# A change to a kernel

A Trainium2 kernel in raw Bass. Each change is traced through the code before it is run; then its result is given, and at the end why.

## The inputs

From the reference program:

~~~python
kernel_name = 'mk_flamingo_gated_d1_seqx_r8_a1e227'
~~~

The reference program's inputs, by name, type and shape:

~~~text
x: float32 [16, 128, 128]
ctx_1024: float32 [16, 128, 128]
mask_Bx1xSxS2_ik0: int32 [16, 1, 128, 128]
g_xattn: float32 [1]
g_ffn: float32 [1]
L0_xattn_w_q: float32 [128, 128]
L0_xattn_b_q: float32 [128]
L0_xattn_w_k: float32 [128, 128]
L0_xattn_b_k: float32 [128]
L0_xattn_w_v: float32 [128, 128]
L0_xattn_b_v: float32 [128]
L0_xattn_w_out: float32 [128, 128]
L0_xattn_b_out: float32 [128]
L0_ffn_gate_w: float32 [8, 128]
L0_ffn_gate_b: float32 [8]
L0_ffn_w1: float32 [8, 128, 176]
L0_ffn_b1: float32 [8, 176]
L0_ffn_w3: float32 [8, 128, 176]
L0_ffn_b3: float32 [8, 176]
L0_ffn_w2: float32 [8, 176, 128]
L0_ffn_b2: float32 [8, 128]
L0_ffn_sw1: float32 [128, 176]
L0_ffn_sb1: float32 [176]
L0_ffn_sw3: float32 [128, 176]
L0_ffn_sb3: float32 [176]
L0_ffn_sw2: float32 [176, 128]
L0_ffn_sb2: float32 [128]
~~~

## The kernel

This version passes the check below. Parts that the changes do not touch are left out, as marked.

~~~python
from contextlib import ExitStack
import concourse.bass as bass
from concourse import mybir
F32 = mybir.dt.float32
F32R = mybir.dt.float32r
BF16 = mybir.dt.bfloat16
I32 = mybir.dt.int32
ALU = mybir.AluOpType
ACT = mybir.ActivationFunctionType
AX = mybir.AxisListType
P = 128
B = 16
D = 128
H = 16
DK = D // H
E = 8
HID = 176
ROWS = (E + 1) * HID
TILES = -(-ROWS // P)
BIAS_ROW = 64
CHUNK = 512
CHUNKS = B * P // CHUNK
G = 4
TERMS = 6 * DK
C_ROW = 96
PARTS = 3
RING = 4
WSLICE = TILES * P // B
LAG = 3
AHEAD = 12
EARLY = 12
EPS = 1e-5
MASKED = -(2.0 ** 60)
QSCALE = float(DK) ** -0.5
BF16_ONES = 1.0 + 0x3F80 / 2.0 ** 23
def build(nc, xc, mk, wqkvo, cols, rows, gate_w, ident, spread, experts, expert_cols, out):
    scratch = nc.dram_tensor("parts_scratch", (RING, 10 * DK, H * P), BF16, kind="Internal").ap()
    with ExitStack() as ctx:
        def sb(name, shape, dt=F32):
            return ctx.enter_context(nc.sbuf_tensor(name, shape, dt))
        def sem(name):
            return ctx.enter_context(nc.semaphore(name))
        def sems(name, n):
            return [sem(f"{name}{k}") for k in range(n)]
        bank = [ctx.enter_context(nc.psum_tensor(f"bank{k}", [P, 512], F32)) for k in range(8)]
# ... lines 46 to 109 left out
        weight_t = sb("weight_t", [P, B * P], BF16)
# ... lines 111 to 124 left out
        s_ident = sem("s_ident")
# ... lines 126 to 129 left out
        s_weight_zero = sem("s_weight_zero")
# ... lines 131 to 203 left out
        N_FIRST, N_CONST = 16 * 3, 16 * 3
        ROUTE_STEPS = 24
        def number(b):
            return 4 * b[0] + b[1]
        def place(b, n=RING):
            return b[1] % n
        def used(b, n=RING):
            return b[0] * (4 // n) + b[1] // n
        def after(b, n):
            return (b[0], b[1] + n)
        def exists(b):
            return not isinstance(b[0], int) or number(b) >= 0
        def need(eng, s, value):
            if not isinstance(value, int) or value > 0:
                eng.wait_ge(s, value)
        def apart(eng):
            eng.sem_inc(s_apart, 1)
        def in_bank_pair(m):
            return m % 2
        def twin(m):
            return m % 2 if m < TILES - 1 else 2
        def deep(m):
            return m % 4 if m < TILES - 1 else 4
        def before(c, m, where):
            back = next(d for d in range(1, 2 * TILES) if d == 5 or where((m - d) % TILES) == where(m))
            return TILES * c + m - back + 1
        def walk_tiles(eng, stage, late=None, lag=0, finish=None, finish_at=0, beside=None):
            def step(c, m, c_before):
                if m < TILES:
                    stage(c, m)
                if late is not None and m - lag < TILES:
                    if m >= lag:
                        late(c, m - lag)
                    elif c_before is not None:
                        late(c_before, m - lag + TILES)
                if finish is not None:
                    if m == TILES + finish_at:
                        finish(c)
                    elif m == finish_at and c_before is not None:
                        finish(c_before)
            for m in range(AHEAD):
                step(0, m, None)
                beside(m)
            with eng.Fori(0, CHUNKS - 1) as c:
                for m in range(AHEAD, TILES):
                    step(c, m, c)
                for m in range(AHEAD):
                    step(c + 1, m, c)
            for m in range(AHEAD, TILES + AHEAD):
                step(CHUNKS - 1, m, CHUNKS - 2)
        block = ctx.enter_context(nc.Block())
        @block.sync
        def _(sp):
            def load(b):
                need(sp, s_xbias, number(b) - RING + 1)
                need(sp, s_mask, number(b) - RING + 1)
                need(sp, s_qkv, number(b) - RING + 1)
                sp.dma_start(xin[:, place(b), :], xc[number(b)]).then_inc(s_loaded[place(b)], 16)
                sp.dma_start(mask_in[:, place(b), :], mk[number(b)]).then_inc(s_loaded[place(b)], 16)
            def store_parts(b):
                sp.wait_ge(s_parts, number(b) + 1)
                apart(sp)
                need(sp, s_stack[place(b)], 48 * used(b))
                sp.dma_start(scratch[place(b), 0:2 * PARTS * DK].rearrange("(n d) (h t) -> (d h) n t", d=DK, h=H),
                             qk_parts[:, place(b, 2)]).then_inc(s_scratch[place(b, 2)], 16)
            def fill_stacks(b):
                sp.wait_ge(s_scratch[place(b, 2)], 16 * used(b, 2) + 16)
                row = 0
                for n in (3, 2, 1):
                    apart_qk = (2 * PARTS - n) * DK
                    src = scratch[place(b), 0:2 * apart_qk].rearrange("(w r) x -> r w x", w=2)[0:n * DK]
                    sp.dma_start(stack[row:row + n * DK, place(b)].rearrange("r w h t -> r w (h t)"), src)\
                        .then_inc(s_stack[place(b)], 16)
                    row += n * DK
            def fill_max_rows(b):
                sp.wait_ge(s_c_t_sb, number(b) + 1)
                sp.dma_start(stack[C_ROW:C_ROW + PARTS, place(b), 0], max_t[:, place(b, 2), :])\
                    .then_inc(s_c_row[place(b)], 16)
            def load_weights(b):
                need(sp, s_wlo, number(b) - 1)
                apart(sp)
                c = bass.ds(number(b) * WSLICE, WSLICE)
                sp.dma_start(we_in[:, place(b, 2)], experts[:, :, c]).then_inc(s_experts[place(b, 2)], 16)
# ... lines 287 to 294 left out
            sp.dma_start(spread_sb[:], spread).then_inc(s_spread_in, 16)
            def padded(n):
                sp.wait_ge(s_pad_q, 2 * n)
                sp.wait_ge(s_pad_k, 3 * n)
            store_parts((0, 0))
            padded(1)
            fill_stacks((0, 0))
            store_parts((0, 1))
            padded(2)
            fill_stacks((0, 1))
            fill_max_rows((0, 0))
            store_parts((0, 2))
            load_weights((0, 0))
            padded(RING)
            def step(s, nxt=True, new=True, stack2=True, more=True):
                if more:
                    load(after(s, 4))
                if stack2:
                    fill_stacks(after(s, 2))
                if nxt:
                    fill_max_rows(after(s, 1))
                    load_weights(after(s, 1))
                if new:
                    store_parts(after(s, 3))
            with sp.Fori(0, 3) as i:
                for j in range(4):
                    step((i, j))
            step((3, 0), more=False)
            step((3, 1), more=False, new=False)
            step((3, 2), more=False, new=False, stack2=False)
            with sp.Fori(0, CHUNKS) as c:
                sp.wait_ge(s_result, c + 1)
# ... lines 327 to 331 left out
        def _(pool):
            def pad_k(n):
                for m, (a, b, value) in enumerate(((32, 64, 0.0), (64, 96, 0.0), (96, 128, BF16_ONES))):
                    pool.memset(stack[a:b, n, 1].rearrange("p h t -> p (h t)").bitcast(F32), value).then_inc(s_pad_k, 1)
                    pool.wait_ge(s_pad_k, 3 * n + m + 1)
# ... lines 337 to 341 left out
            def scale1(b):
                pool.wait_ge(s_stat1, number(b) + 1)
                apart(pool)
                pool.tensor_scalar(var1[:], mv1[:, place(b, 2), 1:2], EPS, None, ALU.add).then_inc(s_var1, 1)
                pool.wait_ge(s_var1, number(b) + 1)
                need(pool, s_xn, number(b) - 1)
                k = slice(place(b, 2), place(b, 2) + 1)
                apart(pool)
                pool.tensor_tensor(rstd1[:, k], var1[:], half[:], ALU.pow).then_inc(s_rstd1, 1)
                pool.wait_ge(s_rstd1, number(b) + 1)
                apart(pool)
                pool.tensor_scalar(shift1[:, k], mv1[:, place(b, 2), 0:1], rstd1[:, k], -1.0,
                                   ALU.mult, ALU.mult).then_inc(s_shift1, 1)
            def bias_x(b):
                need(pool, s_x1, number(b) - RING + 1)
                pool.tensor_tensor(x_bias[:, place(b), :], xin[:, place(b), 0:D], bo_gated[:], ALU.add)\
                    .then_inc(s_xbias, 1)
            def cut_max(b):
                pool.wait_ge(s_max, 4 * number(b) + 4)
                need(pool, s_c_t, number(b))
                m = neg_max[:, place(b, 2), :]
                apart(pool)
                pool.tensor_copy(max_parts[:, 0:H], m).then_inc(s_c1, 1)
                pool.wait_ge(s_c1, number(b) + 1)
                pool.tensor_tensor(max_rest[:], m, max_parts[:, 0:H], ALU.subtract).then_inc(s_crest, 1)
                pool.wait_ge(s_crest, number(b) + 1)
                apart(pool)
                pool.tensor_copy(max_parts[:, H:2 * H], max_rest[:]).then_inc(s_c2, 1)
                pool.wait_ge(s_c2, number(b) + 1)
                pool.tensor_tensor(max_parts[:, 2 * H:3 * H], max_rest[:], max_parts[:, H:2 * H], ALU.subtract)\
                    .then_inc(s_c, 1)
            def scale2(b):
                pool.wait_ge(s_stat2, number(b) + 1)
                need(pool, s_xn2, number(b))
                apart(pool)
                pool.tensor_scalar(var2[:], mv2[:, 1:2], EPS, None, ALU.add).then_inc(s_var2, 1)
                pool.wait_ge(s_var2, number(b) + 1)
                pool.tensor_tensor(rstd2[:], var2[:], half[:], ALU.pow).then_inc(s_rstd2, 1)
            def slice_of(b):
                return bass.ds(number(b) * WSLICE, WSLICE)
            def weights_hi(b):
                pool.wait_ge(s_experts[place(b, 2)], 16 * used(b, 2) + 16)
                apart(pool)
                pool.tensor_copy(we_hi[:, :, slice_of(b)], we_in[:, place(b, 2)]).then_inc(s_whi, 1)
            def weights_lo(b):
                pool.wait_ge(s_whi, number(b) + 1)
                pool.tensor_tensor(we_lo[:, :, slice_of(b)], we_in[:, place(b, 2)], we_hi[:, :, slice_of(b)],
                                   ALU.subtract).then_inc(s_wlo, 1)
            def x_lo_part(b):
                pool.wait_ge(s_xhi, number(b) + 1)
                c = bass.ds(number(b) * P, P)
                pool.tensor_tensor(x_lo[:, c], xn2_t[:], x_hi[:, c], ALU.subtract).then_inc(s_xlo, 1)
            scale1((0, 0))
            pool.wait_ge(s_first, N_FIRST)
            pool.tensor_scalar(bq_scaled[:], cols_sb[:, 0:1], QSCALE, None, ALU.mult).then_inc(s_bq, 1)
            pool.wait_ge(s_bq, 1)
            pad_k(0)
            scale1((0, 1))
            pool.tensor_copy(ident_bf[:], ident_sb[:]).then_inc(s_ident, 1)
            pool.wait_ge(s_ident, 1)
            pad_k(1)
            scale1((0, 2))
            pool.wait_ge(s_shift1, 3)
            pad_k(2)
            pad_k(3)
            pool.memset(weight_t[:], 0.0).then_inc(s_weight_zero, 1)
            cut_max((0, 0))
            pool.wait_ge(s_tanh, 1)
            pool.wait_ge(s_const, N_CONST)
            pool.tensor_scalar(bo_gated[:], rows_sb[:, 0:D], tanh_g[:, 0:1], None, ALU.mult).then_inc(s_bo, 1)
            pool.wait_ge(s_bo, 1)
            for j in range(3):
                bias_x((0, j))
            def step(s, prev=True, nxt=True, new=True):
                if new:
                    scale1(after(s, 3))
                weights_hi(s)
                if nxt:
                    cut_max(after(s, 1))
                if prev:
                    scale2(after(s, -1))
                if new:
                    bias_x(after(s, 3))
                weights_lo(s)
                if prev:
                    x_lo_part(after(s, -1))
            step((0, 0), prev=False)
            with pool.Fori(0, 3) as i:
                for j in range(1, 5):
                    step((i, j))
            step((3, 1), new=False)
            step((3, 2), new=False)
            step((3, 3), new=False, nxt=False)
            def cut_hidden(c, m):
                n = TILES * c + m
                pool.wait_ge(s_hid_hi, n + 1)
                need(pool, s_layer2, before(c, m, deep))
                pool.tensor_tensor(hid_lo[:, deep(m)], hid[:, twin(m)], hid_hi[:, deep(m)], ALU.subtract)\
                    .then_inc(s_hid_lo, 1)
            def beside(m):
                if m == 2:
                    scale2((3, 3))
                if m == 4:
                    x_lo_part((3, 3))
            walk_tiles(pool, cut_hidden, beside=beside)
        @block.scalar
        def _(act_e):
            def normalise(b):
                act_e.wait_ge(s_shift1, number(b) + 1)
                need(act_e, s_xn_t, number(b) - 1)
                k = slice(place(b, 2), place(b, 2) + 1)
                act_e.activation(xn[:, place(b, 2), :], xin[:, place(b), 0:D], ACT.Identity, bias=shift1[:, k],
                                 scale=rstd1[:, k]).then_inc(s_xn, 1)
            def copy_xn_t(b):
                act_e.wait_ge(s_xn_t, number(b) + 1)
                need(act_e, s_qkv, number(b))
                act_e.activation(xn_t[:], in_bank[:, 384:512], ACT.Copy).then_inc(s_xn_t_sb, 1)
            def copy_qk(b):
                act_e.wait_ge(s_qkv, number(b) + 1)
                need(act_e, s_rest1, number(b))
                act_e.activation(qk[:, 0:P], in_bank[:, 0:P], ACT.Identity, bias=bq_scaled[:, 0:1],
                                 scale=QSCALE).then_inc(s_qk_sb, 1)
                act_e.activation(qk[:, P:2 * P], in_bank[:, P:2 * P], ACT.Identity, bias=cols_sb[:, 1:2])\
                    .then_inc(s_qk_sb, 1)
            def copy_v(b):
                need(act_e, s_value, 4 * number(b) - 4 * (RING - 1))
                act_e.activation(v_one[:, place(b), :, 0:DK],
                                 in_bank[:, 256:384].rearrange("p (h d) -> p h d", d=DK), ACT.Copy)\
                    .then_inc(s_v_sb, 1)
            def copy_max_t(b):
                act_e.wait_ge(s_c_t, number(b) + 1)
                o = after(b, -2)
                if exists(o):
                    act_e.wait_ge(s_c_row[place(o)], 16 * used(o) + 16)
                act_e.activation(max_t[:, place(b, 2), :], turn_bank[0:PARTS * H, 0:P // 2].bitcast(BF16), ACT.Copy)\
                    .then_inc(s_c_t_sb, 1)
            def exp(b, g):
                act_e.wait_ge(s_shifted, 4 * number(b) + g + 1)
                need(act_e, s_value, 4 * number(b) + g - 3)
                act_e.activation(probs[:, g, :], prob_bank[g % 2][:, :], ACT.Exp).then_inc(s_exp, 1)
            def copy_values(b):
                act_e.wait_ge(s_value, 4 * number(b) + 4)
                need(act_e, s_value_t, number(b))
                act_e.activation(values[:], value_bank[:, :], ACT.Copy).then_inc(s_value_sb, 1)
            def copy_attn_t(b):
                act_e.wait_ge(s_attn_t, number(b) + 1)
                need(act_e, s_proj, number(b))
                act_e.activation(attn_t[:], out_bank[:, 0:P], ACT.Identity, bias=cols_sb[:, 2:3])\
                    .then_inc(s_attn_t_sb, 1)
            def copy_xn2_t(b):
                act_e.wait_ge(s_xn2_t, number(b) + 1)
                need(act_e, s_logit, number(b))
                need(act_e, s_xlo, number(b))
                act_e.activation(xn2_t[:], out_bank[:, 0:P], ACT.Copy).then_inc(s_xn2_t_sb, 1)
                act_e.activation(x_hi[:, bass.ds(number(b) * P, P)], out_bank[:, 0:P], ACT.Copy).then_inc(s_xhi, 1)
            def copy_logits(b):
                act_e.wait_ge(s_logit, number(b) + 1)
                act_e.activation(logits[:, bass.ds(number(b), 1), :].rearrange("p n e -> p (n e)"),
                                 out_bank[:, 0:E], ACT.Copy).then_inc(s_logit_sb, 1)
            normalise((0, 0))
            copy_xn_t((0, 0))
            act_e.wait_ge(s_bq, 1)
            copy_qk((0, 0))
            act_e.wait_ge(s_pad_v, 2)
            copy_v((0, 0))
            act_e.activation(tanh_g[:], cols_sb[:, 3:5], ACT.Tanh).then_inc(s_tanh, 1)
            normalise((0, 1))
            copy_xn_t((0, 1))
            copy_qk((0, 1))
            copy_v((0, 1))
            normalise((0, 2))
            act_e.wait_ge(s_spread_in, 16)
            act_e.activation(spread_bf[:], spread_sb[:], ACT.Copy).then_inc(s_spread_bf, 1)
            copy_xn_t((0, 2))
            copy_max_t((0, 0))
            copy_qk((0, 2))
            copy_v((0, 2))
            def route_exp(group):
                n = slice(0, EARLY) if group == 0 else slice(EARLY, B)
                act_e.wait_ge(s_route, ROUTE_STEPS * group + 2)
                act_e.activation(r_a[:, n], r_a[:, n], ACT.Exp).then_inc(s_route_exp, 1)
            def copy_weights(count, first, entries, turned):
                act_e.wait_ge(s_weight_t, count)
                act_e.wait_ge(s_weight_zero, 1)
                act_e.activation(weight_t[0:PARTS * (E + 1), first * P:(first + entries) * P],
                                 turned[0:PARTS * (E + 1), 0:entries * P // 2].bitcast(BF16), ACT.Copy)\
                    .then_inc(s_weight_sb, 1)
            def step(s, prev=True, nxt=True, new=True):
                if prev:
                    copy_values(after(s, -1))
                if new:
                    normalise(after(s, 3))
                    copy_xn_t(after(s, 3))
                if prev:
                    copy_attn_t(after(s, -1))
                exp(s, 0)
                exp(s, 1)
                if new:
                    copy_qk(after(s, 3))
                    copy_v(after(s, 3))
                exp(s, 2)
                if nxt:
                    copy_max_t(after(s, 1))
                exp(s, 3)
                if prev:
                    copy_xn2_t(after(s, -1))
                    copy_logits(after(s, -1))
            step((0, 0), prev=False)
            with act_e.Fori(0, 3) as i:
                for j in range(1, 5):
                    step((i, j))
            step((3, 1), new=False)
            route_exp(0)
            step((3, 2), new=False)
            step((3, 3), new=False, nxt=False)
            copy_weights(1, 0, 8, score_bank[0])
            copy_weights(2, 8, 4, score_bank[1])
            copy_values((3, 3))
            act_e.wait_ge(s_const, N_CONST)
            def copy_z3(c, m):
                act_e.wait_ge(s_z3, TILES * c + m + 1)
                need(act_e, s_z, before(c, m, twin))
                act_e.activation(z3[:, twin(m)], z3_bank[in_bank_pair(m)][:, :], ACT.Identity,
                                 bias=ecols_sb[:, 1, m:m + 1]).then_inc(s_z3_sb, 1)
            def silu(c, m):
                act_e.wait_ge(s_z, TILES * c + m + 1)
                need(act_e, s_hid, before(c, m, twin))
                act_e.activation(act[:, twin(m)], z[:, twin(m)], ACT.Silu).then_inc(s_act, 1)
            def copy_y(c):
                act_e.wait_ge(s_layer2, TILES * c + TILES)
                act_e.activation(y_t[:], y_bank[:, :], ACT.Copy, scale=tanh_g[:, 1:2]).then_inc(s_y_sb, 1)
            def beside(m):
                if m == 1:
                    copy_attn_t((3, 3))
                if m == 3:
                    copy_xn2_t((3, 3))
                if m == 4:
                    copy_logits((3, 3))
                if m == 5:
                    route_exp(1)
                if m == AHEAD - 1:
                    copy_weights(3, EARLY, 4, yt_bank)
            walk_tiles(act_e, copy_z3, silu, 1, copy_y, LAG, beside)
        @block.vector
        def _(dve):
            def stats1(b):
                dve.wait_ge(s_loaded[place(b)], 32 * used(b) + 32)
                need(dve, s_stat1, number(b))
                dve.bn_stats(bn1[:], xin[:, place(b), 0:D]).then_inc(s_bn1, 1)
                dve.wait_ge(s_bn1, number(b) + 1)
                need(dve, s_shift1, number(b) - 1)
                apart(dve)
                dve.bn_aggr(mv1[:, place(b, 2), :], bn1[:]).then_inc(s_stat1, 1)
            def add_of_mask(b):
                dve.wait_ge(s_loaded[place(b)], 32 * used(b) + 32)
                need(dve, s_shifted, 4 * number(b) - 4 * (RING - 1))
                apart(dve)
                dve.tensor_scalar(mask_add[:, place(b), :], mask_in[:, place(b), :], 0.0, MASKED,
                                  ALU.is_equal, ALU.mult).then_inc(s_mask, 1)
            def part(b, i):
                return qk_parts[:, place(b, 2), i:2 * PARTS - i:2 * PARTS - 1 - 2 * i]
            qk_pair = qk[:].rearrange("p (w t) -> p w t", w=2)
            rest_pair = qk_rest[:].rearrange("p (w t) -> p w t", w=2)
            def cut1(b):
                dve.wait_ge(s_qk_sb, 2 * number(b) + 2)
                need(dve, s_scratch[place(b, 2)], 16 * used(b, 2))
                dve.tensor_copy(part(b, 0), qk_pair).then_inc(s_part1, 1)
            def cut2(b):
                dve.wait_ge(s_part1, number(b) + 1)
                dve.tensor_tensor(rest_pair, qk_pair, part(b, 0), ALU.subtract).then_inc(s_rest1, 1)
            def cut3(b):
                dve.wait_ge(s_rest1, number(b) + 1)
                dve.tensor_copy(part(b, 1), rest_pair).then_inc(s_part2, 1)
            def cut4(b):
                dve.wait_ge(s_part2, number(b) + 1)
                dve.tensor_tensor(part(b, 2), rest_pair, part(b, 1), ALU.subtract).then_inc(s_parts, 1)
            def cut_qk(b):
                for cut in (cut1, cut2, cut3, cut4):
                    cut(b)
            def row_max(b, g):
                dve.wait_ge(s_score, 4 * number(b) + g + 1)
                if g == 0:
                    need(dve, s_c, number(b) - 1)
                dve.tensor_reduce(neg_max[:, place(b, 2), G * g:G * g + G],
                                  score_bank[g % 2][:, :].rearrange("p (h k) -> p h k", h=G), AX.X, ALU.max,
                                  negate=True).then_inc(s_max, 1)
            def divide(b):
                dve.wait_ge(s_value_t, number(b) + 1)
                t = turn_bank[:, :].rearrange("p (h c) -> p h c", c=32)
                dve.reciprocal(recip[:].rearrange("p (h c) -> p h c", c=1), t[:, :, DK:DK + 1]).then_inc(s_recip, 1)
                dve.wait_ge(s_recip, number(b) + 1)
                need(dve, s_attn_t, number(b))
                dve.tensor_tensor(attn[:].rearrange("p (h d) -> p h d", d=DK), t[:, :, 0:DK],
                                  recip[:].rearrange("p (h c) -> p h c", c=1).broadcast_to([P, H, DK]),
                                  ALU.mult).then_inc(s_attn, 1)
            def residual(b):
                dve.wait_ge(s_proj, number(b) + 1)
                dve.wait_ge(s_xbias, number(b) + 1)
                x1_b = x1[:, bass.ds(number(b), 1), :].rearrange("p n d -> p (n d)")
                dve.scalar_tensor_tensor(x1_b, out_bank[:, 0:D], tanh_g[:, 0:1], x_bias[:, place(b), :],
                                         ALU.mult, ALU.add).then_inc(s_x1, 1)
                dve.wait_ge(s_x1, number(b) + 1)
                apart(dve)
                dve.bn_stats(bn2[:], x1_b).then_inc(s_bn2, 1)
            def stats2(b):
                dve.wait_ge(s_bn2, number(b) + 1)
                need(dve, s_xn2, number(b))
                apart(dve)
                dve.bn_aggr(mv2[:], bn2[:]).then_inc(s_stat2, 1)
            def normalise2(b):
                dve.wait_ge(s_rstd2, number(b) + 1)
                need(dve, s_xn2_t, number(b))
                dve.tensor_scalar(xn2[:], x1[:, bass.ds(number(b), 1), :].rearrange("p n d -> p (n d)"),
                                  mv2[:, 0:1], rstd2[:], ALU.subtract, ALU.mult).then_inc(s_xn2, 1)
            def pad_q(n):
                for a, b in ((32, 64), (64, 128)):
                    dve.memset(stack[a:b, n, 0].rearrange("p h t -> p (h t)").bitcast(F32), 0.0).then_inc(s_pad_q, 1)
            pad_q(0)
            stats1((0, 0))
            add_of_mask((0, 0))
            pad_q(1)
            stats1((0, 1))
            cut_qk((0, 0))
            add_of_mask((0, 1))
            stats1((0, 2))
            pad_q(2)
            cut_qk((0, 1))
            add_of_mask((0, 2))
            pad_q(3)
            for g in range(4):
                row_max((0, 0), g)
            cut_qk((0, 2))
            chain = 0
            def then(ins):
                nonlocal chain
                chain += 1
                ins.then_inc(s_route, 1)
                dve.wait_ge(s_route, chain)
            def entries(group):
                return slice(0, EARLY) if group == 0 else slice(EARLY, B)
            def col(t, group):
                n = entries(group)
                return t[:, n].rearrange("p (n c) -> p n c", c=1).broadcast_to([P, n.stop - n.start, E])
            def row(t, group):
                n = entries(group)
                return t.rearrange("p (n e) -> p n e", n=1).broadcast_to([P, n.stop - n.start, E])
            def route_shift(group):
                n = entries(group)
                dve.wait_ge(s_logit_sb, n.stop)
                then(dve.tensor_reduce(r_max[:, n], logits[:, n], AX.X, ALU.max))
                then(dve.tensor_tensor(r_a[:, n], logits[:, n], col(r_max, group), ALU.subtract))
            def route_score(group):
                n = entries(group)
                dve.wait_ge(s_const, N_CONST)
                dve.wait_ge(s_route_exp, group + 1)
                then(dve.tensor_reduce(r_sum[:, n], r_a[:, n], AX.X, ALU.add))
                then(dve.reciprocal(r_sum[:, n], r_sum[:, n]))
                then(dve.tensor_tensor(r_score[:, n], r_a[:, n], col(r_sum, group), ALU.mult))
                then(dve.tensor_tensor(r_bias[:, n], r_score[:, n], row(rows_sb[:, D:D + E], group), ALU.add))
            def route_pick(group, k):
                n = entries(group)
                then(dve.tensor_reduce(r_max[:, n], r_bias[:, n], AX.X, ALU.max))
                then(dve.tensor_tensor(r_pick[:, n], r_bias[:, n], col(r_max, group), ALU.is_equal))
                then(dve.tensor_tensor(r_pick[:, n], r_pick[:, n], row(rows_sb[:, D + E:D + 2 * E], group), ALU.mult))
                then(dve.tensor_reduce(r_max[:, n], r_pick[:, n], AX.X, ALU.max))
                then(dve.tensor_tensor(r_sel[:, k, n], r_pick[:, n], col(r_max, group), ALU.is_equal))
                if k == 0:
                    then(dve.scalar_tensor_tensor(r_bias[:, n], r_sel[:, 0, n], -3e38, r_bias[:, n],
                                                  ALU.mult, ALU.add))
            def route_weights(group):
                n = entries(group)
                then(dve.tensor_tensor(r_pick[:, n], r_sel[:, 0, n], r_sel[:, 1, n], ALU.add))
                then(dve.memset(weight[:, n, E:E + 1], 1.0))
                then(dve.tensor_tensor(weight[:, n, 0:E], r_score[:, n], r_pick[:, n], ALU.mult))
            def route_cut(group):
                n = entries(group)
                then(dve.tensor_copy(weight_parts[:, n, 0], weight[:, n]))
                then(dve.tensor_tensor(weight_rest[:, n], weight[:, n], weight_parts[:, n, 0], ALU.subtract))
                then(dve.tensor_copy(weight_parts[:, n, 1], weight_rest[:, n]))
                then(dve.tensor_tensor(weight_parts[:, n, 2], weight_rest[:, n], weight_parts[:, n, 1], ALU.subtract))
            def step(s, prev=True, nxt=True, new=True, route=False):
                p, n, w = after(s, -1), after(s, 1), after(s, 3)
                if new:
                    stats1(w)
                if nxt:
                    row_max(n, 0)
                    row_max(n, 1)
                if prev:
                    divide(p)
                if nxt:
                    row_max(n, 2)
                    row_max(n, 3)
                if new:
                    add_of_mask(w)
                if route:
                    route_shift(0)
                if prev:
                    residual(p)
                    stats2(p)
                if new:
                    cut1(w)
                    cut2(w)
                if prev:
                    normalise2(p)
                if new:
                    cut3(w)
                    cut4(w)
            dve.wait_ge(s_tanh, 1)
            step((0, 0), prev=False)
            with dve.Fori(0, 3) as i:
                for j in range(1, 5):
                    step((i, j))
            step((3, 1), new=False, route=True)
            route_score(0)
            route_pick(0, 0)
            step((3, 2), new=False)
            route_pick(0, 1)
            route_weights(0)
            route_cut(0)
            assert chain == ROUTE_STEPS
            step((3, 3), new=False, nxt=False)
            def gate(c, m):
                n = TILES * c + m
                dve.wait_ge(s_z1, n + 1)
                dve.wait_ge(s_z3_sb, n + 1)
                need(dve, s_act, before(c, m, twin))
                dve.scalar_tensor_tensor(z[:, twin(m)], z1_bank[in_bank_pair(m)][:, :], ecols_sb[:, 0, m:m + 1],
                                         z3[:, twin(m)], ALU.add, ALU.mult).then_inc(s_z, 1)
            def weigh(c, m):
                n = TILES * c + m
# ... lines 772 to 776 left out
                dve.wait_ge(s_hid, n + 1)
                need(dve, s_layer2, before(c, m, deep))
                dve.tensor_copy(hid_hi[:, deep(m)], hid[:, twin(m)]).then_inc(s_hid_hi, 1)
            def finish(c):
                dve.wait_ge(s_y_t, c + 1)
                x1_c = x1[:, bass.ds(4 * c, 4), :].rearrange("p n d -> p (n d)")
                dve.tensor_tensor(x1_c, yt_bank[:, :], x1_c, ALU.add).then_inc(s_result, 1)
            def beside(m):
                if m == 1:
                    divide((3, 3))
                if m == 2:
                    residual((3, 3))
                    stats2((3, 3))
                if m == 3:
                    normalise2((3, 3))
                if m == 5:
                    route_shift(1)
                if m == 6:
                    route_score(1)
                if m in (7, 8):
                    route_pick(1, m - 7)
                if m == 9:
                    route_weights(1)
                if m == 10:
                    route_cut(1)
            walk_tiles(dve, gate, weigh, 1, finish, LAG + 2, beside)
        @block.tensor
        def _(pe):
            def turn_xn(b):
                pe.wait_ge(s_xn, number(b) + 1)
                need(pe, s_v_sb, number(b))
                pe.transpose(in_bank[:, 384:512], xn[:, place(b, 2), :], ident_sb[:]).then_inc(s_xn_t, 1)
            def project_in(b):
                pe.wait_ge(s_xn_t_sb, number(b) + 1)
                ctx_t = xin[:, place(b), D:2 * D]
                pe.matmul(in_bank[:, 0:P], w_sb[:, 0:D], xn_t[:], start=True, stop=True)
                pe.matmul(in_bank[:, P:2 * P], w_sb[:, D:2 * D], ctx_t, start=True, stop=True)
                pe.matmul(in_bank[:, 2 * P:3 * P], ctx_t, w_sb[:, 2 * D:3 * D], start=True, stop=True)\
                    .then_inc(s_qkv, 1)
            def scores(b, g):
                if g == 0:
                    pe.wait_ge(s_stack[place(b)], 48 * used(b) + 48)
                    pe.wait_ge(s_mask, number(b) + 1)
                need(pe, s_max, 4 * number(b) + g - 1)
                o = score_bank[g % 2]
                for n in range(G):
                    pe.matmul(o[:, n * P:(n + 1) * P], stack[0:C_ROW, place(b), 0, G * g + n, :],
                              stack[0:C_ROW, place(b), 1, G * g + n, :], start=n == 0, stop=False,
                              skip_group_check=True)
                pe.matmul(o[:, :].rearrange("p (n k) -> p n k", n=G), ident_bf[:],
                          mask_add[:, place(b), 0:P].rearrange("p (n k) -> p n k", n=1).broadcast_to([P, G, P]),
                          start=False, stop=True, skip_group_check=True).then_inc(s_score, 1)
            def shifted(b, g):
                if g == 0:
                    pe.wait_ge(s_c_row[place(b)], 16 * used(b) + 16)
                need(pe, s_exp, 4 * number(b) + g - 1)
                o = prob_bank[g % 2]
                for n in range(G):
                    pe.matmul(o[:, n * P:(n + 1) * P], stack[:, place(b), 1, G * g + n, :],
                              stack[:, place(b), 0, G * g + n, :], start=n == 0, stop=False,
                              skip_group_check=True)
                pe.matmul(o[:, :].rearrange("p (n k) -> p n k", n=G), ident_bf[:],
                          mask_add[:, place(b), P:2 * P].rearrange("p (n k) -> p n k", n=1).broadcast_to([P, G, P]),
                          start=False, stop=True, skip_group_check=True).then_inc(s_shifted, 1)
            def weigh_values(b, g):
                pe.wait_ge(s_exp, 4 * number(b) + g + 1)
                if g == 0:
                    pe.wait_ge(s_v_sb, number(b) + 1)
                    need(pe, s_value_sb, number(b))
                for n in range(G):
                    mm = pe.matmul(value_bank[32 * n:32 * n + 32, g * P:(g + 1) * P], v_one[:, place(b), G * g + n, :],
                                   probs[:, g, n * P:(n + 1) * P], start=True, stop=True)
                mm.then_inc(s_value, 1)
            def turn_values(b):
                pe.wait_ge(s_value_sb, number(b) + 1)
                pe.wait_ge(s_c_t_sb, number(b) + 2 if not isinstance(b[0], int) else min(number(b) + 2, B))
                for g in range(4):
                    t = pe.transpose(turn_bank[:, g * P:(g + 1) * P], values[:, g * P:(g + 1) * P], ident_sb[:])
                t.then_inc(s_value_t, 1)
            def turn_attn(b):
                pe.wait_ge(s_attn, number(b) + 1)
                need(pe, s_logit_sb, number(b))
                pe.transpose(out_bank[:, 0:P], attn[:], ident_sb[:]).then_inc(s_attn_t, 1)
            def project_out(b):
                pe.wait_ge(s_attn_t_sb, number(b) + 1)
                pe.matmul(out_bank[:, 0:P], attn_t[:], w_sb[:, 3 * D:4 * D], start=True, stop=True)\
                    .then_inc(s_proj, 1)
            def turn_max(b):
                pe.wait_ge(s_c, number(b) + 1)
                need(pe, s_attn, number(b) - 1)
                apart(pe)
                pe.transpose(turn_bank[0:PARTS * H, 0:P // 2].bitcast(BF16), max_parts[:], ident_bf[:]).then_inc(s_c_t, 1)
            def turn_xn2(b):
                pe.wait_ge(s_xn2, number(b) + 1)
                pe.transpose(out_bank[:, 0:P], xn2[:], ident_sb[:]).then_inc(s_xn2_t, 1)
            def route(b):
                pe.wait_ge(s_xhi, number(b) + 1)
                pe.matmul(out_bank[:, 0:E], xn2_t[:], gate_sb[:], start=True, stop=True).then_inc(s_logit, 1)
            pe.wait_ge(s_first, N_FIRST)
            turn_xn((0, 0))
            project_in((0, 0))
            turn_xn((0, 1))
            project_in((0, 1))
            pe.wait_ge(s_ident, 1)
            for g in range(4):
                scores((0, 0), g)
            turn_xn((0, 2))
            turn_max((0, 0))
            project_in((0, 2))
            pe.wait_ge(s_const, N_CONST)
            def step(s, prev=True, nxt=True, new=True):
                p, n, w = after(s, -1), after(s, 1), after(s, 3)
                if nxt:
                    scores(n, 0)
                    scores(n, 1)
                else:
                    shifted(s, 0)
                    shifted(s, 1)
                if prev:
                    turn_values(p)
                if nxt:
                    scores(n, 2)
                    scores(n, 3)
                if new:
                    turn_xn(w)
                if prev:
                    turn_attn(p)
                if nxt:
                    shifted(s, 0)
                    shifted(s, 1)
                if prev:
                    project_out(p)
                if new:
                    project_in(w)
                weigh_values(s, 0)
                shifted(s, 2)
                if nxt:
                    turn_max(n)
                weigh_values(s, 1)
                shifted(s, 3)
                weigh_values(s, 2)
                if prev:
                    turn_xn2(p)
                weigh_values(s, 3)
                if prev:
                    route(p)
            step((0, 0), prev=False)
            with pe.Fori(0, 3) as i:
                for j in range(1, 5):
                    step((i, j))
            step((3, 1), new=False)
            step((3, 2), new=False)
            step((3, 3), new=False, nxt=False)
            def turn_weights(first, entries, into):
                for t in range(entries):
                    tr = pe.transpose(into[0:PARTS * (E + 1), 64 * t:64 * t + 64].bitcast(BF16),
                                      weight_parts[:, first + t].rearrange("p i e -> p (i e)"), ident_bf[:])
                tr.then_inc(s_weight_t, 1)
            pe.wait_ge(s_route, ROUTE_STEPS)
            turn_weights(0, 8, score_bank[0])
            turn_weights(8, 4, score_bank[1])
            pe.wait_ge(s_spread_bf, 1)
            pe.wait_ge(s_wlo, 13)
            pe.wait_ge(s_xlo, EARLY)
            pe.wait_ge(s_exp, 4 * B)
            pe.wait_ge(s_v_sb, B)
            pe.wait_ge(s_weight_sb, 2)
            def layer1(c, m):
                cols_m = slice(m * P, (m + 1) * P)
                tok = bass.ds(c * CHUNK, CHUNK)
                k = in_bank_pair(m)
                for w, o, done, read in ((1, z3_bank[k], s_z3, s_z3_sb), (0, z1_bank[k], s_z1, s_z)):
                    need(pe, read, before(c, m, in_bank_pair))
                    pe.matmul(o[:, :], we_hi[:, w, cols_m], x_hi[:, tok], start=True, stop=False)
                    pe.matmul(o[:, :], we_hi[:, w, cols_m], x_lo[:, tok], start=False, stop=False)
                    pe.matmul(o[:, :], we_lo[:, w, cols_m], x_hi[:, tok], start=False, stop=True).then_inc(done, 1)
                need(pe, s_hid, before(c, m, in_bank_pair))
                pe.matmul(spread_bank[k][:, :], spread_bf[:, cols_m], weight_t[:, tok],
                          start=True, stop=True).then_inc(s_spread, 1)
            def layer2(c, m):
                n = TILES * c + m
# ... lines 958 to 963 left out
                pe.matmul(y_bank[:, :], we_hi[:, 2, cols_m], hid_lo[:, deep(m)], start=False, stop=m == TILES - 1)\
                    .then_inc(s_layer2, 1)
            def turn_y(c):
                pe.wait_ge(s_y_sb, c + 1)
                for t in range(CHUNK // P):
                    tr = pe.transpose(yt_bank[:, t * P:(t + 1) * P], y_t[:, t * P:(t + 1) * P], ident_sb[:])
                tr.then_inc(s_y_t, 1)
            def beside(m):
                if m == 0:
                    turn_values((3, 3))
                if m == 1:
                    turn_attn((3, 3))
                if m == 2:
                    project_out((3, 3))
                if m == 3:
                    turn_xn2((3, 3))
                if m == 4:
                    route((3, 3))
                if m == 9:
                    pe.wait_ge(s_wlo, B)
                if m == AHEAD - 1:
                    pe.wait_ge(s_route, 2 * ROUTE_STEPS)
                    turn_weights(EARLY, 4, yt_bank)
                    pe.wait_ge(s_weight_sb, 3)
                    pe.wait_ge(s_xlo, B)
            walk_tiles(pe, layer1, layer2, LAG, turn_y, LAG + 1, beside)
def kernel(**inputs):
    import numpy as np
# ... lines 992 to 998 left out
    def all_rows(routed, shared, first):
        a = np.concatenate([routed, shared[None]], 0)
        a = np.moveaxis(a, 0, first).reshape(*([D] if first else []), ROWS)
        return np.pad(a, [(0, 0)] * (a.ndim - 1) + [(0, TILES * P - ROWS)])
    w1 = all_rows(f["L0_ffn_w1"], f["L0_ffn_sw1"], 1)
# ... lines 1004 to 1006 left out
    bias = (TILES - 1) * P + BIAS_ROW
    w2[bias:bias + E + 1] = np.concatenate([f["L0_ffn_b2"], f["L0_ffn_sb2"][None]])
    w2 = w2.reshape(TILES, P, D).transpose(1, 0, 2).reshape(P, TILES * D)
    is_bias = np.zeros(TILES * P, np.float32)
# ... lines 1011 to 1017 left out
    def everywhere(*rows):
        return np.broadcast_to(np.concatenate(rows)[None], (P, sum(map(len, rows))))
# ... lines 1020 to 1033 left out
    aps = {name: nc.dram_tensor(name, a.shape, mybir.dt.from_np(a.dtype), kind="ExternalInput").ap()
           for name, a in arrays.items()}
    out = nc.dram_tensor("out", (B * P, D), F32, kind="ExternalOutput").ap()
# ... lines 1037 to 1040 left out
~~~

## The check

Each version is built for the chip and then run in the instruction-level simulator with its race detector on. The run must end, and the outputs must be finite and agree with the reference within bounds. A version can fail by a data race, a semaphore race, a deadlock, NaN or inf, wrong values, a read of memory that it has not written, or a refusal by the build. The simulator fills memory that was never written with NaN and refuses most reads of bytes that still belong to an earlier tile.

## Change 1, to the kernel above

~~~diff
--- before.py
+++ after.py
@@ -231,6 +231,8 @@
             def step(c, m, c_before):
                 if m < TILES:
                     stage(c, m)
+                if c_before is None:
+                    beside(m)
                 if late is not None and m - lag < TILES:
                     if m >= lag:
                         late(c, m - lag)
@@ -243,7 +245,6 @@
                         finish(c_before)
             for m in range(AHEAD):
                 step(0, m, None)
-                beside(m)
             with eng.Fori(0, CHUNKS - 1) as c:
                 for m in range(AHEAD, TILES):
                     step(c, m, c)
@@ -301,9 +302,9 @@
             fill_stacks((0, 0))
             store_parts((0, 1))
             padded(2)
+            store_parts((0, 2))
             fill_stacks((0, 1))
             fill_max_rows((0, 0))
-            store_parts((0, 2))
             load_weights((0, 0))
             padded(RING)
             def step(s, nxt=True, new=True, stack2=True, more=True):
@@ -398,13 +399,11 @@
             pad_k(0)
             scale1((0, 1))
             pool.tensor_copy(ident_bf[:], ident_sb[:]).then_inc(s_ident, 1)
-            pool.wait_ge(s_ident, 1)
-            pad_k(1)
             scale1((0, 2))
             pool.wait_ge(s_shift1, 3)
+            pad_k(1)
             pad_k(2)
             pad_k(3)
-            pool.memset(weight_t[:], 0.0).then_inc(s_weight_zero, 1)
             cut_max((0, 0))
             pool.wait_ge(s_tanh, 1)
             pool.wait_ge(s_const, N_CONST)
@@ -412,6 +411,7 @@
             pool.wait_ge(s_bo, 1)
             for j in range(3):
                 bias_x((0, j))
+            pool.memset(weight_t[:], 0.0).then_inc(s_weight_zero, 1)
             def step(s, prev=True, nxt=True, new=True):
                 if new:
                     scale1(after(s, 3))
@@ -439,9 +439,9 @@
                 pool.tensor_tensor(hid_lo[:, deep(m)], hid[:, twin(m)], hid_hi[:, deep(m)], ALU.subtract)\
                     .then_inc(s_hid_lo, 1)
             def beside(m):
+                if m == 0:
+                    scale2((3, 3))
                 if m == 2:
-                    scale2((3, 3))
-                if m == 4:
                     x_lo_part((3, 3))
             walk_tiles(pool, cut_hidden, beside=beside)
         @block.scalar
@@ -510,12 +510,12 @@
             copy_qk((0, 1))
             copy_v((0, 1))
             normalise((0, 2))
+            copy_xn_t((0, 2))
+            copy_qk((0, 2))
+            copy_v((0, 2))
             act_e.wait_ge(s_spread_in, 16)
             act_e.activation(spread_bf[:], spread_sb[:], ACT.Copy).then_inc(s_spread_bf, 1)
-            copy_xn_t((0, 2))
             copy_max_t((0, 0))
-            copy_qk((0, 2))
-            copy_v((0, 2))
             def route_exp(group):
                 n = slice(0, EARLY) if group == 0 else slice(EARLY, B)
                 act_e.wait_ge(s_route, ROUTE_STEPS * group + 2)
@@ -553,10 +553,17 @@
             step((3, 1), new=False)
             route_exp(0)
             step((3, 2), new=False)
-            step((3, 3), new=False, nxt=False)
+            copy_values((3, 2))
+            exp((3, 3), 0)
+            exp((3, 3), 1)
+            copy_attn_t((3, 2))
+            exp((3, 3), 2)
+            exp((3, 3), 3)
             copy_weights(1, 0, 8, score_bank[0])
+            copy_values((3, 3))
             copy_weights(2, 8, 4, score_bank[1])
-            copy_values((3, 3))
+            copy_xn2_t((3, 2))
+            copy_logits((3, 2))
             act_e.wait_ge(s_const, N_CONST)
             def copy_z3(c, m):
                 act_e.wait_ge(s_z3, TILES * c + m + 1)
@@ -571,13 +578,13 @@
                 act_e.wait_ge(s_layer2, TILES * c + TILES)
                 act_e.activation(y_t[:], y_bank[:, :], ACT.Copy, scale=tanh_g[:, 1:2]).then_inc(s_y_sb, 1)
             def beside(m):
-                if m == 1:
+                if m == 0:
                     copy_attn_t((3, 3))
+                if m == 2:
+                    copy_xn2_t((3, 3))
                 if m == 3:
-                    copy_xn2_t((3, 3))
+                    copy_logits((3, 3))
                 if m == 4:
-                    copy_logits((3, 3))
-                if m == 5:
                     route_exp(1)
                 if m == AHEAD - 1:
                     copy_weights(3, EARLY, 4, yt_bank)
@@ -661,16 +668,16 @@
             add_of_mask((0, 0))
             pad_q(1)
             stats1((0, 1))
+            pad_q(2)
             cut_qk((0, 0))
             add_of_mask((0, 1))
             stats1((0, 2))
-            pad_q(2)
+            pad_q(3)
             cut_qk((0, 1))
             add_of_mask((0, 2))
-            pad_q(3)
+            cut_qk((0, 2))
             for g in range(4):
                 row_max((0, 0), g)
-            cut_qk((0, 2))
             chain = 0
             def then(ins):
                 nonlocal chain
@@ -719,7 +726,7 @@
                 then(dve.tensor_tensor(weight_rest[:, n], weight[:, n], weight_parts[:, n, 0], ALU.subtract))
                 then(dve.tensor_copy(weight_parts[:, n, 1], weight_rest[:, n]))
                 then(dve.tensor_tensor(weight_parts[:, n, 2], weight_rest[:, n], weight_parts[:, n, 1], ALU.subtract))
-            def step(s, prev=True, nxt=True, new=True, route=False):
+            def step(s, prev=True, nxt=True, new=True, route=0):
                 p, n, w = after(s, -1), after(s, 1), after(s, 3)
                 if new:
                     stats1(w)
@@ -733,8 +740,10 @@
                     row_max(n, 3)
                 if new:
                     add_of_mask(w)
-                if route:
+                if route == 1:
                     route_shift(0)
+                if route == 2:
+                    route_pick(0, 0)
                 if prev:
                     residual(p)
                     stats2(p)
@@ -751,15 +760,18 @@
             with dve.Fori(0, 3) as i:
                 for j in range(1, 5):
                     step((i, j))
-            step((3, 1), new=False, route=True)
+            step((3, 1), new=False, route=1)
             route_score(0)
-            route_pick(0, 0)
-            step((3, 2), new=False)
+            step((3, 2), new=False, route=2)
             route_pick(0, 1)
+            divide((3, 2))
             route_weights(0)
             route_cut(0)
             assert chain == ROUTE_STEPS
-            step((3, 3), new=False, nxt=False)
+            residual((3, 2))
+            stats2((3, 2))
+            normalise2((3, 2))
+            divide((3, 3))
             def gate(c, m):
                 n = TILES * c + m
                 dve.wait_ge(s_z1, n + 1)
@@ -783,21 +795,19 @@
                 dve.tensor_tensor(x1_c, yt_bank[:, :], x1_c, ALU.add).then_inc(s_result, 1)
             def beside(m):
                 if m == 1:
-                    divide((3, 3))
-                if m == 2:
                     residual((3, 3))
                     stats2((3, 3))
-                if m == 3:
+                if m == 2:
                     normalise2((3, 3))
+                if m == 4:
+                    route_shift(1)
                 if m == 5:
-                    route_shift(1)
-                if m == 6:
                     route_score(1)
-                if m in (7, 8):
-                    route_pick(1, m - 7)
+                if m in (6, 7):
+                    route_pick(1, m - 6)
+                if m == 8:
+                    route_weights(1)
                 if m == 9:
-                    route_weights(1)
-                if m == 10:
                     route_cut(1)
             walk_tiles(dve, gate, weigh, 1, finish, LAG + 2, beside)
         @block.tensor
@@ -877,21 +887,18 @@
             project_in((0, 0))
             turn_xn((0, 1))
             project_in((0, 1))
+            turn_xn((0, 2))
+            project_in((0, 2))
             pe.wait_ge(s_ident, 1)
             for g in range(4):
                 scores((0, 0), g)
-            turn_xn((0, 2))
             turn_max((0, 0))
-            project_in((0, 2))
             pe.wait_ge(s_const, N_CONST)
             def step(s, prev=True, nxt=True, new=True):
                 p, n, w = after(s, -1), after(s, 1), after(s, 3)
                 if nxt:
                     scores(n, 0)
                     scores(n, 1)
-                else:
-                    shifted(s, 0)
-                    shifted(s, 1)
                 if prev:
                     turn_values(p)
                 if nxt:
@@ -901,9 +908,8 @@
                     turn_xn(w)
                 if prev:
                     turn_attn(p)
-                if nxt:
-                    shifted(s, 0)
-                    shifted(s, 1)
+                shifted(s, 0)
+                shifted(s, 1)
                 if prev:
                     project_out(p)
                 if new:
@@ -926,15 +932,28 @@
                     step((i, j))
             step((3, 1), new=False)
             step((3, 2), new=False)
-            step((3, 3), new=False, nxt=False)
             def turn_weights(first, entries, into):
                 for t in range(entries):
                     tr = pe.transpose(into[0:PARTS * (E + 1), 64 * t:64 * t + 64].bitcast(BF16),
                                       weight_parts[:, first + t].rearrange("p i e -> p (i e)"), ident_bf[:])
                 tr.then_inc(s_weight_t, 1)
+            shifted((3, 3), 0)
+            turn_values((3, 2))
+            shifted((3, 3), 1)
+            weigh_values((3, 3), 0)
+            turn_attn((3, 2))
+            shifted((3, 3), 2)
+            weigh_values((3, 3), 1)
+            shifted((3, 3), 3)
+            project_out((3, 2))
             pe.wait_ge(s_route, ROUTE_STEPS)
             turn_weights(0, 8, score_bank[0])
+            weigh_values((3, 3), 2)
             turn_weights(8, 4, score_bank[1])
+            weigh_values((3, 3), 3)
+            turn_xn2((3, 2))
+            turn_values((3, 3))
+            route((3, 2))
             pe.wait_ge(s_spread_bf, 1)
             pe.wait_ge(s_wlo, 13)
             pe.wait_ge(s_xlo, EARLY)
@@ -970,14 +989,12 @@
                 tr.then_inc(s_y_t, 1)
             def beside(m):
                 if m == 0:
-                    turn_values((3, 3))
+                    turn_attn((3, 3))
                 if m == 1:
-                    turn_attn((3, 3))
+                    project_out((3, 3))
                 if m == 2:
-                    project_out((3, 3))
+                    turn_xn2((3, 3))
                 if m == 3:
-                    turn_xn2((3, 3))
-                if m == 4:
                     route((3, 3))
                 if m == 9:
                     pe.wait_ge(s_wlo, B)
~~~

### Trace

1. Hunks in order.
 - walk_tiles: `beside(m)` moves from after `step(0, m, None)` to between `stage` and `late`, under `c_before is None`.
 - SP prologue: `store_parts((0, 2))` precedes `fill_stacks((0, 1))` (scratch slot 2, s_scratch[0]).
 - Pool prologue: the s_ident self-wait goes, `pad_k(1)` moves after the s_shift1 wait, and the weight_t memset moves after `bias_x`.
 - Pool beside: scale2 at m=0, x_lo_part at m=2.
 - ACT prologue: spread_bf and `copy_max_t((0, 0))` come after `copy_v((0, 2))`.
 - ACT tail: the step for (3,3) is opened up and mixed with copy_weights and copy_values.
 - ACT beside: each item one m earlier.
 - DVE prologue: pad_q earlier; `cut_qk((0, 2))` before the row_max of (0,0).
 - DVE tail: `route` becomes a number, `route_pick(0, 0)` goes inside step (3,2), and step (3,3) is opened up.
 - DVE beside: earlier.
 - PE prologue: `project_in((0, 2))` before `scores((0, 0), g)`.
 - PE tail: step (3,3) opened up, with turn_weights into score_bank[0] and [1] inside it. PE beside: earlier.

2. Does walk_tiles still call each beside once? Only `step(0, m, None)` for m=0..11 passes None. The Fori body passes c and the last loop passes CHUNKS-2=2. All four callers supply a function. Twelve calls per engine, as before.

3. Prologue cycle: DVE needs s_qk_sb>=6 in `cut1((0, 2))` before any row_max. ACT `copy_qk((0, 2))` needs s_qkv>=3 and s_rest1>=2. PE now runs `project_in((0, 2))` before the scores, and its turn_xn needs s_v_sb>=2 from `copy_v((0, 1))`. s_rest1=2 comes from `cut_qk((0, 1))`, earlier on DVE. No edge returns to row_max, so the cycle is absent.

4. Is qk_parts[0] still being read when `cut1((0, 2))` overwrites it? used((0,2),2)=1, so s_scratch[0]>=16 is required: `store_parts((0, 0))` has landed. On SP that store stands first. `store_parts((0, 2))` waits s_parts>=3 and raises s_scratch[0] to 32 only after the DVE wait for 16 has been passed, so no foreign increment meets that wait. `fill_stacks((0, 2))` waits for 32.

5. Rest of `cut_qk((0, 2))`: cut2 overwrites qk_rest, last read by `cut4((0, 1))`. It waits s_part1>=3, posted by a later DVE instruction than cut4; the Trainium skill's VectorE page says that queue is strict FIFO and that an unheld instruction may start early. Could the write overtake the read? cut1 (a whole tensor_copy) and its completion lie between, and a FIFO pipeline consumes cut4's inputs before cut1 completes. Order holds.

6. SP order: padded(2) needs s_pad_q>=4 and s_pad_k>=6. pad_k(1) now follows s_shift1>=3, which needs `stats1((0, 2))`, behind `cut_qk((0, 0))` on DVE. That needs nothing from SP beyond the loads. `fill_stacks((0, 0))` precedes padded(2), so the scores can proceed. `fill_stacks((0, 1))` still follows padded(2), so zeros do not overwrite stack rows 32..47.

7. Removed s_ident wait on Pool: ident_bf is read by PE after `pe.wait_ge(s_ident, 1)`. `scale1((0, 2))` shares no bytes with it; its rstd1 slot 0 is guarded by s_xn>=1. weight_t: ACT `copy_weights` waits s_weight_zero>=1, wherever the memset stands. pad_k self-waits run 3n+m+1 in order 0,1,2,3.

8. PE tail, b=15. shifted 0: s_c_row[3]>=64 (SP step (3,2) does `fill_max_rows((3, 3))`) and s_exp>=59. turn_values(14): s_value_sb>=15, ACT's first tail item; s_c_t_sb>=16 from `copy_max_t((3, 3))` in ACT step (3,2). shifted 1: s_exp>=60. weigh 0: s_exp>=61, s_value_sb>=15. turn_attn(14): s_attn>=15 from DVE `divide((3, 2))`, which needs s_value_t>=15, already issued; s_logit_sb>=14 is in ACT step (3,2). shifted 2 needs s_exp>=61; weigh 1 and shifted 3 need 62.

9. ACT against that: exp 0 waits s_shifted>=61, exp 1 waits 62 and s_value>=58, copy_attn_t(14) waits s_attn_t>=15, then exp 2 needs 63. PE issues shifted 1 before turn_attn and shifted 2 after it without needing the copy. project_out(14) follows shifted 3. No cycle.

10. Routing: shift 2, score 4, pick 6, pick 5, weights 3, cut 4 total 24; the assert holds. DVE reaches route_cut(0) before `residual((3, 2))`, and PE waits for 24 after project_out, so neither blocks the other. Every route instruction goes through `then`, so the interleaving in step (3,2) keeps the chain order.

11. Do turn_weights overwrite unread scores? turn_max(15) waited s_c>=16, which follows s_max>=64, so all row_max reads are done. ACT reads score_bank[0] after s_weight_t>=1 while PE writes score_bank[1] and value_bank.

12. Then weigh 2 (s_exp>=63) and weigh 3 (64). turn_xn2(14) needs s_xn2>=15, hence residual(14) and Pool `scale2((3, 2))` in its step (3,3). turn_values(15) needs s_value_sb>=16: ACT copies values after copy_weights 1 with s_value>=64 and s_value_t>=15. turn_bank was released by s_attn>=15. route(14) waits s_xhi>=15, after copy_weights 2, whose turn PE has issued. All advance.

13. Walk, m=0 and 1: layer1(0,0), then turn_attn(15) with s_attn>=16 from `divide((3, 3))` before DVE's walk and s_logit_sb>=15. ACT copy_z3(0,0) then copy_attn_t(15). DVE gate(0,1), residual(15), stats2(15), weigh(0,0): s_proj=16 comes from PE beside(1). Pool's cut_hidden(0,0) needs that weigh, then scale2(15) gets s_stat2>=16.

14. m=2: normalise2(15) needs s_rstd2=16; Pool needs only s_hid_hi>=1, given at DVE m=1. PE layer1(0,2) needs s_hid>=1, then turn_xn2; ACT copy_xn2_t before silu(0,1); DVE weigh(0,1) comes after normalise2. No loop. m=3: route(15) and copy_logits. m=4: route_shift(1) needs s_logit_sb>=16, and ACT route_exp(1) precedes silu(0,3), which DVE needs later. m=9 ends at 48; PE asks for it at m=11.

15. Banks at the boundary: the aliases are left out. Layer1 starts after s_exp>=64, s_v_sb>=16, s_weight_sb>=2 and now also s_value_sb>=16 through turn_values(15), a stronger state than before. The beside work keeps to turn_bank and out_bank, freed earlier than before layer2 starts at m=3 or yt_bank is used at m=11. Parts of layer2 and weigh are left out.

16. No fault was found. The riskiest access is the early turn_values(15) into turn_bank, closed by `pe.wait_ge(s_attn, number(b) + 1)` in turn_attn(14). The forecast is that the version passes.

Verdict before the run: it passes the check (chance of passing: 87 in 100).

### Result

The version passed the check.

## Why change 1 passed

A near version deadlocked:

~~~text
DeadlockException: Deadlock detected!
simulate(): machine quiescent with 41 timeline(s) still parked — deadlock:
  core 0 I-1346: parked on SemWait { wait: SyncWait { sync_type: semaphore, id: 170, ant_name: Some("s_xn2_t"), wait_mode: sem_ge_imm, wait_value: Some(16), wait_reg: None }, receive_overhead_ns: 4 }
  core 0 I-2125: parked on SemWait { wait: SyncWait { sync_type: semaphore, id: 168, ant_name: Some("s_rstd2"), wait_mode: sem_ge_imm, wait_value: Some(16), wait_reg: None }, receive_overhead_ns: 11 }
[cut]
~~~

From that version to this one:

~~~diff
--- before.py
+++ after.py
@@ -440,7 +440,7 @@
                     .then_inc(s_hid_lo, 1)
             def beside(m):
-                if m == 1:
+                if m == 0:
                     scale2((3, 3))
-                if m == 3:
+                if m == 2:
                     x_lo_part((3, 3))
             walk_tiles(pool, cut_hidden, beside=beside)
@@ -993,7 +993,7 @@
                 if m == 1:
                     project_out((3, 3))
+                if m == 2:
+                    turn_xn2((3, 3))
                 if m == 3:
-                    turn_xn2((3, 3))
-                if m == 4:
                     route((3, 3))
                 if m == 9:
~~~

The walk is the fragile place. `step` runs `stage(c, m)`, `beside(m)`, then `late`, so a beside wait on entry 15 holds up the same engine's late work. This is an ordering rule from the code.

Pool now runs `scale2((3, 3))` at m=0, behind `cut_hidden(0,0)`. That needs `s_hid_hi` >= 1, given by DVE's weigh(0,0) at m=1, before `normalise2((3, 3))` at m=2. PE now runs `turn_xn2((3, 3))` at m=2, behind layer1(0,2), which needs `s_hid` >= 1.

In the near version `scale2` stood at m=1, behind `cut_hidden(0,1)`, which needs `s_hid_hi` >= 2. That comes from weigh(0,1), which DVE issues only after `normalise2`, and `normalise2` waits `s_rstd2` >= 16 from `scale2`. The parked `s_rstd2` wait of 16 is that one.

`turn_xn2` at m=3 closes a second ring, likely sufficient alone (not run). layer1(0,3) needs `s_hid` >= 2; weigh(0,1), which presumably posts it, presumably needs silu(0,1), both through lines in the part left out; silu(0,1) follows `copy_xn2_t((3, 3))`, which waits `s_xn2_t` >= 16. That is the other parked wait, though the first ring alone would also leave it unmet.

On a chip. No chip run of this version is shown, and a pass in the simulator leaves that open.

The trace in hindsight. The forecast was right. Steps 13 and 14 decided it: they place `scale2` after "cut_hidden(0,0)" and find that Pool "needs only s_hid_hi>=1", exactly the count the near version raised to 2.

Step 5 misattributes a fact: "the Trainium skill's VectorE page says that queue is strict FIFO". The strict-FIFO statement is on the TensorE and PSUM pages; the VectorE page says that an instruction not held starts earlier.

Step 1 says of the ACT beside "each item one m earlier", but `copy_weights(3, EARLY, 4, yt_bank)` stays at `m == AHEAD - 1`. The slip does not touch the verdict.

Step 15 concerns bank aliases that are left out, so its boundary claim rested partly on unprinted lines. It also lists turn_bank, which no beside item names any more: `turn_values((3, 3))` and `divide((3, 3))` now stand before the walk. The passing run settles that doubt for the simulator only.

To carry over. When work is moved between trips of a walk shared by several engines, check for each moved wait which tile's late work stands behind it, and whether its producer needs that same tile.
